# A change to a kernel

A Trainium2 kernel in Tile. Each change is traced through the code before it is run; then its result is given, and at the end why.

## The inputs

From the reference program:

~~~python
kernel_name = 'mk_perceiver_d2_seqx_r4_6a7776'
~~~

The reference program's inputs, by name, type and shape:

~~~text
x: float32 [16, 64, 256]
ctx_1024: float32 [16, 1024, 256]
L0_xattn_Wq: float32 [256, 16, 64]
L0_xattn_bq: float32 [16, 64]
L0_xattn_Wk: float32 [256, 16, 64]
L0_xattn_bk: float32 [16, 64]
L0_xattn_Wv: float32 [256, 16, 64]
L0_xattn_bv: float32 [16, 64]
L0_xattn_Wo: float32 [16, 64, 256]
L0_xattn_bo: float32 [256]
L0_attn_wq: float32 [256, 64]
L0_attn_bq: float32 [64]
L0_attn_wqc: float32 [64, 128]
L0_attn_bqc: float32 [128]
L0_attn_wqr: float32 [256, 128]
L0_attn_bqr: float32 [128]
L0_attn_wkv: float32 [256, 64]
L0_attn_bkv: float32 [64]
L0_attn_wkr: float32 [256, 128]
L0_attn_bkr: float32 [128]
L0_attn_wkc: float32 [64, 128]
L0_attn_bkc: float32 [128]
L0_attn_wv: float32 [64, 256]
L0_attn_bv: float32 [256]
L0_attn_wo: float32 [256, 256]
L0_attn_bo: float32 [256]
L0_ffn_theta: float32 [256, 256]
L0_ffn_phi: float32 [256, 256]
L0_ffn_theta_noise: float32 [256, 256]
L0_ffn_phi_noise: float32 [256, 256]
L1_xattn_gamma_x: float32 [256]
L1_xattn_beta_x: float32 [256]
L1_xattn_gamma_l: float32 [256]
L1_xattn_beta_l: float32 [256]
L1_xattn_Wq: float32 [256, 512]
L1_xattn_Wkv: float32 [256, 1024]
L1_xattn_Wo: float32 [512, 256]
L1_attn_Wq: float32 [256, 1024]
L1_attn_Wk: float32 [256, 1024]
L1_attn_Wv: float32 [256, 1024]
L1_attn_Wpost: float32 [1024, 256]
L1_ffn_Wr: float32 [256, 8]
L1_ffn_W1: float32 [8, 256, 1024]
L1_ffn_W2: float32 [8, 1024, 256]
~~~

## The kernel

This version passes the check below. Parts that the changes do not touch are left out, as marked.

~~~python
from contextlib import ExitStack
import concourse.bass as bass
import concourse.tile as tile
from concourse import mybir
from concourse.masks import make_identity
from concourse._compat import with_exitstack
F32 = mybir.dt.float32
AF = mybir.ActivationFunctionType
ALU = mybir.AluOpType
AX = mybir.AxisListType
P = 128
B, M, D = 16, 64, 256
NTOK = B * M
NT = NTOK // P
NC = D // P
N = 1024
NKT = N // P
EPS = 1e-5
MASKED = -3.0e38
TWO_PI = 6.283185307179586
ROUND = 12582912.0
C_XBQ, C_XBV = 0, 8
C_BQ, C_BKV, C_BQC, C_BKC, C_BQR, C_BQRS, C_BKR, C_BKRS = range(16, 24)
C_GL, C_BL, C_GX, C_BX = 24, 26, 28, 30
C_XBK = 32
NCOL = 48
R_XBO, R_BV, R_BO = 0, 256, 512
NROW = 768
R_XBK, R_XBQ = 0, 1024
NROWB = 2048
A_WQ, A_WKV, A_WQR, A_WQRS, A_WKR, A_WKRS = 0, 64, 128, 256, 384, 512
# ... lines 32 to 66 left out
):
    nc = tc.nc
    glob = ctx.enter_context(tc.tile_pool(name="glob", bufs=1))
    small = ctx.enter_context(tc.tile_pool(name="small", bufs=4))
    ps = ctx.enter_context(tc.tile_pool(name="ps", bufs=3, space=bass.MemoryType.PSUM))
    xs = glob.tile([P, NT, D], F32, tag="xs", name="xs")
    ident = glob.tile([P, P], F32, tag="ident", name="ident")
    cols = glob.tile([P, NCOL], F32, tag="cols", name="cols")
    eps = glob.tile([P, 1], F32, tag="eps", name="eps")
    cstat = glob.tile([P, B * NKT, 2], F32, tag="cstat", name="cstat")
    cshift, crstd = cstat[:, :, 0], cstat[:, :, 1]
    def pin(ins):
        return tc.keep_in_program_order(ins)
    in_order = []
    def matmul(*args, **kwargs):
        ins = nc.tensor.matmul(*args, **kwargs)
        return pin(ins) if in_order else ins
    def transpose(*args, **kwargs):
        ins = nc.tensor.transpose(*args, **kwargs)
        return pin(ins) if in_order else ins
    def bank(shape, name):
        return ps.tile(shape, F32, tag="p", name=name)
    def copy(n, dst, src):
        if n % 2:
            nc.scalar.copy(dst, src)
        else:
            nc.vector.tensor_copy(dst, src)
    def load_weight(pool, w, name):
        t = pool.tile([P, w.shape[0] // P, w.shape[1]], F32, tag="w", name=name)
        nc.gpsimd.dma_start(out=t, in_=w.rearrange("(c p) n -> p c n", p=P))
        return t
    def inverse_std(dst, var):
        nc.scalar.activation(dst, var, AF.Sqrt, bias=eps, scale=1.0)
        nc.vector.reciprocal(dst, dst)
    def layer_norm(pool, src, dst, key, n=NT, at=lambda ins: ins):
        st = pool.tile([P, n, 6], F32, tag="ln_st", name=f"st_{key}")
        mv = pool.tile([P, n, 2], F32, tag="ln_mv", name=f"mv_{key}")
        rstd = pool.tile([P, n], F32, tag="ln_rstd", name=f"rstd_{key}")
# ... lines 105 to 113 left out
    def turn_tile(pool, xn, key, gain=None, shift=None):
        hT = pool.tile([P, NC, P], F32, tag="hT", name=f"hT_{key}")
        pt = bank([P, NC, P], f"lnT_{key}")
        for c in range(NC):
            transpose(pt[:, c, :], xn[:, 0, c * P : (c + 1) * P], ident)
        if gain is None:
            nc.vector.tensor_copy(hT, pt)
# ... lines 121 to 128 left out
    def project_tile(dst, w, w0, m, hT):
        for c in range(NC):
            matmul(
                dst, lhsT=w[:, c, w0 : w0 + m], rhs=hT[:, c, :],
                start=(c == 0), stop=(c == NC - 1),
            )
    def soft_exp(pool, s, n, key):
        nmax = small.tile([P, 1], F32, tag="nmax", name=f"nmax_{key}")
        nc.vector.tensor_reduce(nmax, s, AX.X, ALU.max, negate=True)
        pr = pool.tile([P, n], F32, tag="pr", name=f"pr_{key}")
        total = small.tile([P, 1], F32, tag="total", name=f"total_{key}")
        nc.scalar.activation(pr, s, AF.Exp, bias=nmax, scale=1.0, accum_out=total)
        return pr, total
    def soft_norm(pr, total, key):
        inv = small.tile([P, 1], F32, tag="inv", name=f"inv_{key}")
        nc.vector.reciprocal(inv, total)
        nc.vector.tensor_scalar(pr, pr, inv, None, ALU.mult)
    wpool = ctx.enter_context(tc.tile_pool(name="wbig", bufs=4))
    stc = ExitStack()
    cpool = stc.enter_context(tc.tile_pool(name="ctx", bufs=6))
    stx = ExitStack()
    x_h = stx.enter_context(tc.tile_pool(name="x_h", bufs=2))
    early = ExitStack()
    side = early.enter_context(tc.tile_pool(name="side", bufs=1, side="right"))
    prep = ExitStack()
    sp = prep.enter_context(tc.tile_pool(name="prep", bufs=1, side="right"))
    def load_half(pool, b, h, name, t=None):
        if t is None:
            t = pool.tile([P, 4, D], F32, tag="ctx", name=f"{name}_{b}_{h}")
        nc.sync.dma_start(
            out=t,
            in_=context[b, h * 512 : (h + 1) * 512, :].rearrange("(t p) d -> p t d", p=P),
        )
        return t
    def load_ctx(b):
        return [load_half(cpool, b, h, "ctx") for h in range(2)]
# ... lines 165 to 171 left out
    wkT1 = wpool.tile([P, 8, D], F32, tag="w", name="wkT1")
# ... lines 173 to 177 left out
    rows = side.tile([P, NROW], F32, tag="rows", name="rows")
    k2 = side.tile([P, NK2], F32, tag="k2", name="k2")
    aw1 = side.tile([P, NC, 640], F32, tag="aw1", name="aw1")
    aw2 = side.tile([64, 512], F32, tag="aw2", name="aw2")
    awo = side.tile([P, NC, D], F32, tag="awo", name="awo")
    wcs = side.tile([P, NC, 2, D], F32, tag="wcs", name="f_wcs")
    wqb = side.tile([P, NC, 16], F32, tag="wqb", name="x_wqb")
    bqk = side.tile([P, 16], F32, tag="bqk", name="x_bqk")
    xn_x, hT_x = {}, {}
    def norm_x(t):
        xn_x[t] = x_h.tile([P, 1, D], F32, tag="xn_x", name=f"xn_x_{t}")
        layer_norm(x_h, xs[:, t : t + 1, :], xn_x[t], f"x_{t}", 1, pin)
    rowsb = sp.tile([P, NROWB], F32, tag="rowsb", name="rowsb")
    nc.gpsimd.dma_start(out=rowsb, in_=rowsb_in.broadcast_to([P, NROWB]))
    fw = sp.tile([P, NC, 4, D], F32, tag="fw", name="fw")
# ... lines 193 to 200 left out
    def prepare():
        def bias_weights(k):
            prod = sp.tile([P, 1024], F32, tag="prod", name=f"x_prod_{k}")
            bk_row = rowsb[:, R_XBK : R_XBK + 1024]
            other = wq1[:, k, :] if k < NC else rowsb[:, R_XBQ : R_XBQ + 1024]
            dst = wqb[:, k, :] if k < NC else bqk
            pin(nc.gpsimd.tensor_tensor(prod, other, bk_row, ALU.mult))
            pin(nc.vector.tensor_reduce(dst, prod.rearrange("p (h e) -> p h e", e=64), AX.X, ALU.add))
            nc.vector.tensor_scalar(dst, dst, 0.125, None, ALU.mult)
        def forward_weights(c):
            turns = sp.tile([P, 2, D], F32, tag="turns", name=f"f_turns_{c}")
# ... lines 212 to 236 left out
    def small_stages(t):
        v = {}
        def norm(key):
            v["xn"] = a_one.tile([P, 1, D], F32, tag="xn", name=f"xn_{key}_{t}")
            layer_norm(a_one, xs[:, t : t + 1, :], v["xn"], f"{key}_{t}", 1)
        def turn(key):
            v["hT"] = turn_tile(a_one, v["xn"], f"{key}_{t}")
        def project():
            hT = v["hT"]
# ... lines 246 to 251 left out
            cq = a_one.tile([64, P], F32, tag="cq", name=f"cq_{t}")
            ckv = a_one.tile([64, 2, 2, M], F32, tag="ckv", name=f"ckv_{t}")
# ... lines 254 to 259 left out
            qT = a_one.tile([P, 2, P], F32, tag="qT", name=f"a_qT_{t}")
            kT = a_one.tile([P, 2, P], F32, tag="kT", name=f"a_kT_{t}")
            for k, (dst, bc, bcs) in enumerate(((qT, C_BQR, C_BQRS), (kT, C_BKR, C_BKRS))):
                ta = a_one.tile([P, 2, M], F32, tag="ta", name=f"a_ta_{t}_{k}")
                tb = a_one.tile([P, 2, M], F32, tag="tb", name=f"a_tb_{t}_{k}")
# ... lines 265 to 273 left out
        def second():
# ... lines 275 to 290 left out
            vm = a_one.tile([P, 2, D], F32, tag="vm", name=f"a_vm_{t}")
# ... lines 292 to 298 left out
            v["oT"] = a_one.tile([P, 2, P], F32, tag="oT", name=f"a_oT_{t}")
        def self_scores(g):
            sc = bank([P, 8, 64], f"a_s_{t}_{g}")
            for u in range(2):
                at = slice(u * M, (u + 1) * M)
                kbd = a_one.tile([P, 8, 64], F32, tag=f"kbd{u}", name=f"a_kbd_{t}_{g}_{u}")
# ... lines 305 to 311 left out
            pr = a_two.tile([P, 8, 64], F32, tag="pr", name=f"a_pr_{t}_{g}")
            nc.vector.scalar_tensor_tensor(pr, sc, 0.25, causal, ALU.mult, ALU.add)
            mx = small.tile([P, 8], F32, tag="mx", name=f"a_mx_{t}_{g}")
            nc.vector.tensor_reduce(mx, pr, AX.X, ALU.max)
            nc.vector.tensor_tensor(
                pr, pr, mx.unsqueeze(2).broadcast_to([P, 8, 64]), ALU.subtract
            )
            nc.scalar.activation(pr, pr, AF.Exp)
            sm = small.tile([P, 8], F32, tag="sm", name=f"a_sm_{t}_{g}")
            nc.vector.tensor_reduce(sm, pr, AX.X, ALU.add)
            nc.vector.reciprocal(sm, sm)
            nc.vector.tensor_tensor(pr, pr, sm.unsqueeze(2).broadcast_to([P, 8, 64]), ALU.mult)
            v["pr", g] = pr
        def self_turn(g):
            pr = v.pop(("pr", g))
            pt = bank([P, 4, P], f"a_pt_{t}_{g}")
            for j in range(4):
                transpose(
                    pt[:, j, :], pr[:, 2 * j : 2 * j + 2, :].rearrange("p h k -> p (h k)"), ident
                )
            v["pT", g] = a_one.tile([P, 4, P], F32, tag="pT", name=f"a_pT_{t}_{g}")
            nc.scalar.copy(v["pT", g], pt)
        def self_attend(g):
            pT = v.pop(("pT", g))
            po = bank([P, P], f"a_po_{t}_{g}")
            for u in range(2):
                for j in range(4):
                    f0 = g * P + 32 * j
                    matmul(
                        po[32 * j : 32 * j + 32, 64 * u : 64 * u + 64],
                        lhsT=v["vm"][:, u, f0 : f0 + 32], rhs=pT[:, j, 64 * u : 64 * u + 64],
                        start=True, stop=True,
                    )
            nc.scalar.copy(v["oT"][:, g, :], po)
        def finish():
            pw = bank([P, D], f"a_out_{t}")
            for c in range(2):
                matmul(
                    pw, lhsT=v["oT"][:, c, :], rhs=awo[:, c, :], start=(c == 0), stop=(c == 1)
                )
            nc.vector.tensor_tensor(xs[:, t, :], pw, xs[:, t, :], ALU.add)
            nc.gpsimd.tensor_tensor(
                xs[:, t, :], xs[:, t, :], rows[:, R_BO : R_BO + D], ALU.add
            )
            norm("f")
        def forward():
            pf = bank([P, 2, D], f"f_p_{t}")
            for c in range(NC):
                matmul(
                    pf, lhsT=v["hT"][:, c, :], rhs=wcs[:, c, :, :],
                    start=(c == 0), stop=(c == NC - 1),
                )
            sq = a_one.tile([P, 2, D], F32, tag="sq", name=f"f_sq_{t}")
            nc.scalar.activation(sq, pf, AF.Square)
            nc.gpsimd.tensor_tensor(sq[:, 0, :], sq[:, 0, :], sq[:, 1, :], ALU.add)
            nc.scalar.activation(sq[:, 0, :], sq[:, 0, :], AF.Sqrt)
            nc.gpsimd.tensor_tensor(xs[:, t, :], xs[:, t, :], sq[:, 0, :], ALU.add)
        return [
            lambda: (norm("a"), turn("a")),
            project,
            second,
            lambda: self_scores(0),
            lambda: self_scores(1),
            lambda: self_turn(0),
            lambda: (self_attend(0), self_turn(1)),
            lambda: self_attend(1),
            finish,
            lambda: turn("f"),
            forward,
        ]
    st = ExitStack()
    two = st.enter_context(tc.tile_pool(name="x_two", bufs=2))
    one = st.enter_context(tc.tile_pool(name="x_one", bufs=1))
    ps_s = st.enter_context(tc.tile_pool(name="x_ps_s", bufs=2, space=bass.MemoryType.PSUM))
    ps_o = st.enter_context(tc.tile_pool(name="x_ps_o", bufs=1, space=bass.MemoryType.PSUM))
    NPAIR = 8
    NSTEP = B * NPAIR
    PER_TILE = 2 * NPAIR
    ctxT, qT, qk, kb, pT, acc, pct, oT, probs = {}, {}, {}, {}, {}, {}, {}, {}, {}
    def queries(t, g):
        if g == 0:
            qT[t] = one.tile([P, NPAIR, P], F32, tag="qT", name=f"x_qT_{t}")
        pq = bank([P, 4, P], f"x_pq_{t}_{g}")
        for j in range(4):
            i = 4 * g + j
            for c in range(NC):
                matmul(
                    pq[:, j, :], lhsT=wq1[:, c, i * P : (i + 1) * P],
                    rhs=hT_x[t][:, c, :],
                    start=(c == 0), stop=(c == NC - 1),
                )
        for j in range(4):
            i = 4 * g + j
            nc.vector.tensor_scalar(
                qT[t][:, i, :], pq[:, j, :], cols[:, C_XBQ + i : C_XBQ + i + 1], 0.125,
                ALU.add, ALU.mult,
            )
    def key_bias(t):
        kb[t] = two.tile([P, 2, NPAIR], F32, tag="kb", name=f"x_kb_{t}")
        pb = bank([P, NPAIR, 2], f"x_pb_{t}")
        for c in range(NC):
            matmul(
                pb, lhsT=hT_x[t][:, c, :], rhs=wqb[:, c, :],
                start=(c == 0), stop=(c == NC - 1),
            )
        b3 = bqk.rearrange("p (i h) -> p i h", h=2)
        for u in range(2):
            for h in range(2):
                at = slice(64 * u, 64 * u + 64)
                nc.vector.tensor_tensor(
                    kb[t][64 * h : 64 * h + 64, u, :], pb[at, :, h], b3[at, :, h], ALU.add
                )
    def absorb(t, g):
        if g == 0:
            qk[t] = two.tile([P, NC, 2, 16, M], F32, tag="qk", name=f"x_qk_{t}")
        pa = [bank([P, 2, NC, P], f"x_pa_{t}_{g}_{h}") for h in range(2)]
        for j in range(2):
            i = 2 * g + j
            for c in range(NC):
                for h in range(2):
                    r = slice(64 * h, 64 * h + 64)
                    matmul(
                        pa[h][:, j, c, :], lhsT=wkT1[r, i, c * P : (c + 1) * P],
                        rhs=qT[t][r, i, :], start=True, stop=True,
                    )
        for h in range(2):
            for j in range(2):
                i = 2 * g + j
                copy(
                    h, qk[t][:, :, :, 2 * i + h, :],
                    pa[h][:, j].rearrange("p c (u q) -> p c u q", q=M),
                )
    def turn_context(b, g):
        if g == 0:
            ctxT[b] = two.tile([P, NC, N], F32, tag="ctxT", name=f"ctxT_{b}")
        h, c = g // 2, g % 2
        src = ctx_tiles[b][h]
        pt = bank([P, 4, P], f"ctxT_{b}_{g}")
        for k in range(4):
            transpose(pt[:, k, :], src[:, k, c * P : (c + 1) * P], ident)
        copy(g, ctxT[b][:, c, h * 512 : (h + 1) * 512], pt.rearrange("p k t -> p (k t)"))
    def context_stats(b, k):
        stt = small.tile([P, 6], F32, tag="cst", name=f"cst_{b}_{k}")
        pin(nc.vector.bn_stats(stt, ctx_tiles[b][k // 4][:, k % 4, :]))
        nc.vector.bn_aggr(cstat[:, b * NKT + k, :], stt)
    def scores(s):
        b, i = divmod(s, NPAIR)
        t, u = divmod(b, 2)
        sc = ps_s.tile([P, N], F32, tag="s", name=f"x_s_{s}")
        for n in range(2):
            for c in range(NC):
                matmul(
                    sc[:, n * 512 : (n + 1) * 512],
                    lhsT=qk[t][:, c, u, 2 * i : 2 * i + 2, :].rearrange("p h q -> p (h q)"),
                    rhs=ctxT[b][:, c, n * 512 : (n + 1) * 512],
                    start=(c == 0), stop=(c == NC - 1),
                )
        nmax = small.tile([P, 1], F32, tag="nmax", name=f"nmax_x_{s}")
        nc.vector.tensor_reduce(nmax, sc, AX.X, ALU.max, negate=True)
        add = kb[t][:, u, i : i + 1]
        shift = small.tile([P, 1], F32, tag="shift", name=f"shift_x_{s}")
        nc.vector.scalar_tensor_tensor(shift, nmax, add, add, ALU.subtract, ALU.add)
        pr = two.tile([P, N], F32, tag="pr", name=f"pr_x_{s}")
        total = small.tile([P, 1], F32, tag="total", name=f"total_x_{s}")
        nc.scalar.activation(pr, sc, AF.Exp, bias=shift, scale=1.0, accum_out=total)
        probs[s] = pr, total
    def turn_probs(s):
        pr, total = probs.pop(s)
        soft_norm(pr, total, f"x_{s}")
        w, j = divmod(s, 2)
        if j == 0:
            pT[w] = two.tile([P, NKT, 2, P], F32, tag="pT", name=f"x_pT_{w}")
        for h in range(2):
            pt = bank([P, 4, P], f"x_pt_{s}_{h}")
            for k in range(4):
                kk = 4 * h + k
                transpose(pt[:, k, :], pr[:, kk * P : (kk + 1) * P], ident)
            copy(h, pT[w][:, 4 * h : 4 * h + 4, j, :], pt)
    def gather(w, c):
        b, j = divmod(w, NPAIR // 2)
        t, u = divmod(b, 2)
        if u == 0 and j == 0 and c == 0:
            pct[t] = one.tile([P, NC, 16, P], F32, tag="pct", name=f"x_pct_{t}")
        if c == 0:
            acc[w] = ps_o.tile([P, NC, 4, M], F32, tag="o", name=f"x_po_{w}")
        for k in range(NKT):
            matmul(
                acc[w][:, c], lhsT=ctx_tiles[b][k // 4][:, k % 4, c * P : (c + 1) * P],
                rhs=pT[w][:, k], start=(k == 0), stop=(k == NKT - 1),
            )
        if c == NC - 1:
            nc.scalar.copy(
                pct[t][:, :, 4 * j : 4 * j + 4, u * M : (u + 1) * M], acc.pop(w)
            )
            del pT[w]
    def values(t, g):
        if g == 0:
            oT[t] = one.tile([P, NPAIR, P], F32, tag="oT", name=f"x_oT_{t}")
        pv = bank([P, 4, P], f"x_pv_{t}_{g}")
        for j in range(4):
            i = 4 * g + j
            for c in range(NC):
                for h in range(2):
                    e0 = i * P + 64 * h
                    matmul(
                        pv[64 * h : 64 * h + 64, j, :], lhsT=wv1[:, c, e0 : e0 + 64],
                        rhs=pct[t][:, c, 2 * i + h, :],
                        start=(c == 0), stop=(c == NC - 1),
                    )
        bv = cols[:, C_XBV + 4 * g : C_XBV + 4 * g + 4]
        nc.vector.tensor_tensor(
            oT[t][:, 4 * g : 4 * g + 4, :], pv, bv.unsqueeze(2).broadcast_to([P, 4, P]), ALU.add
        )
    def output(t):
        po = bank([P, D], f"x_out_{t}")
        for i in range(NPAIR):
            matmul(
                po, lhsT=oT[t][:, i, :], rhs=wo1[:, i, :],
                start=(i == 0), stop=(i == NPAIR - 1),
            )
        nc.vector.tensor_tensor(xs[:, t, :], po, xs[:, t, :], ALU.add)
        nc.gpsimd.tensor_tensor(
            xs[:, t, :], xs[:, t, :], rows[:, R_XBO : R_XBO + D], ALU.add
        )
    def first_bias(g):
        if g == 0:
            kb[0] = two.tile([P, 2, NPAIR], F32, tag="kb", name="x_kb_0")
        i0 = 4 * g
        pb = bank([P, 4, 2], f"x_pb_0_{g}")
        for j in range(4):
            at = C_XBK + 2 * (i0 + j)
            matmul(
                pb[:, j, :], lhsT=qT[0][:, i0 + j, :], rhs=cols[:, at : at + 2],
                start=True, stop=True,
            )
        for u in range(2):
            for h in range(2):
                nc.vector.tensor_copy(
                    kb[0][64 * h : 64 * h + 64, u, i0 : i0 + 4], pb[64 * u : 64 * u + 64, :, h]
                )
    norm_x(0)
    hT_x[0] = turn_tile(x_h, xn_x.pop(0), "x_0")
    queries(0, 0)
    for g in range(4):
        turn_context(0, g)
    absorb(0, 0)
    absorb(0, 1)
    first_bias(0)
    scores(0)
    queries(0, 1)
    pieces = prepare()
    for s in range(NSTEP):
        b, i = divmod(s, NPAIR)
        t, at = divmod(s, PER_TILE)
        if i == 2 and b + 2 < B:
            ctx_tiles[b + 2] = load_ctx(b + 2)
        if s == NSTEP - PER_TILE + 2:
            wkv4 = load_weight(wpool, l_wkv, "wkv4")
            wqo4 = wpool.tile([P, NC, 1024], F32, tag="w", name="wqo4")
            nc.gpsimd.dma_start(
                out=wqo4[:, 0, :].rearrange("p (c n) -> p c n", c=NC),
                in_=l_wq.rearrange("(c p) n -> p c n", p=P),
            )
            nc.gpsimd.dma_start(
                out=wqo4[:, 1, :].rearrange("p (c n) -> p c n", n=D),
                in_=l_wo.rearrange("(c p) n -> p c n", p=P),
            )
            raw = {hh: load_half(cpool, hh // 2, hh % 2, "l_ctx") for hh in range(2)}
        if s == NSTEP - 6:
            raw[2] = load_half(cpool, 1, 0, "l_ctx")
            inverse_std(crstd, crstd)
            nc.vector.scalar_tensor_tensor(
                cshift, cshift, -1.0, crstd, ALU.mult, ALU.mult
            )
        if s + 1 < NSTEP:
            scores(s + 1)
        turn_probs(s)
        if s >= 2:
            gather((s - 2) // 2, s % 2)
        if b + 1 < B and i % 2 == 0:
            turn_context(b + 1, i // 2)
        if b == 0:
            context_stats(0, i)
        if b + 1 < B:
            for k in (i,) if b else range(2 * i - 8, 2 * i - 6) if i >= 4 else ():
                context_stats(b + 1, k)
        if s < 2:
            absorb(0, 2 + s)
        if s == 1:
            first_bias(1)
        if t and at in (2, 3):
            values(t - 1, at - 2)
        if t and at == 4:
            output(t - 1)
            assert not pieces
            if t == 1:
                prep.close()
                a_one = early.enter_context(tc.tile_pool(name="a_one", bufs=1, side="right"))
                a_two = early.enter_context(tc.tile_pool(name="a_two", bufs=2, side="right"))
            pieces = small_stages(t - 1)
        elif pieces and s > 1:
            pieces.pop(0)()
        if t + 1 < NT:
            if at == 5:
                norm_x(t + 1)
                hT_x[t + 1] = turn_tile(x_h, xn_x.pop(t + 1), f"x_{t + 1}")
            elif at in (7, 8):
                queries(t + 1, at - 7)
            elif at == 9:
                key_bias(t + 1)
            elif 10 <= at < 14:
                absorb(t + 1, at - 10)
    assert not pieces
    for c in range(NC):
        gather(NSTEP // 2 - 1, c)
    for g in range(2):
        values(NT - 1, g)
    output(NT - 1)
    pieces = small_stages(NT - 1)
    st.close()
    stx.close()
    with ExitStack() as st:
        one = st.enter_context(tc.tile_pool(name="l_one", bufs=1))
        two = st.enter_context(tc.tile_pool(name="l_two", bufs=2))
        prp = st.enter_context(tc.tile_pool(name="l_pr", bufs=3))
        kp = st.enter_context(tc.tile_pool(name="l_k", bufs=10))
        ps_s = st.enter_context(tc.tile_pool(name="l_ps_s", bufs=2, space=bass.MemoryType.PSUM))
        ps_o = st.enter_context(tc.tile_pool(name="l_ps_o", bufs=1, space=bass.MemoryType.PSUM))
        NPAIR = 4
        NSTEP = B * NPAIR
        NHALF = 2 * B
        PER_TILE = 2 * NPAIR
        in_order.append(True)
        k4 = wpool.tile([P, 2, N], F32, tag="w", name="k4")
        nc.sync.dma_start(out=k4, in_=k4_in.rearrange("p (u n) -> p u n", u=2))
        spare = wpool.tile([P, 2, 4, D], F32, tag="w", name="l_ctx_spare")
        wq4 = wqo4[:, 0, :].rearrange("p (c n) -> p c n", c=NC)
        wo4 = wqo4[:, 1, :].rearrange("p (c n) -> p c n", n=D)
        eps2 = one.tile([P, 1], F32, tag="eps2", name="l_eps2")
        nc.gpsimd.memset(eps2, EPS * EPS)
        blx = one.tile([P, NC], F32, tag="blx", name="l_blx")
# ... lines 653 to 655 left out
        cnT, kT, qT, vlat, pT, pct, oT, probs = ({} for _ in range(8))
        xn, hT = {}, {}
        def fetch(hh):
            if hh not in raw and hh < NHALF:
                b, h = divmod(hh, 2)
                raw[hh] = load_half(cpool, b, h, "l_ctx", spare[:, 0] if hh % 7 == 3 else None)
        def normalise(qq):
            hh, g = divmod(qq, 2)
            if hh >= NHALF:
                return
            for k in (2 * g, 2 * g + 1):
                at = 4 * hh + k
                nc.scalar.activation(
                    raw[hh][:, k, :], raw[hh][:, k, :], AF.Identity,
                    bias=cshift[:, at : at + 1], scale=crstd[:, at : at + 1],
                )
        def turn_context(qq):
# ... lines 673 to 675 left out
            if g == 0:
                cnT[hh] = two.tile([P, NC, 512], F32, tag="cnT", name=f"l_cnT_{hh}")
# ... lines 678 to 689 left out
        bkv = one.tile([P, 8], F32, tag="bkv", name="l_bkv")
        def shifts():
            pb = bank([P, 8], "l_pb")
            for i in range(8):
                for c in range(NC):
                    matmul(
                        pb[:, i : i + 1], lhsT=wkv4[:, c, i * P : (i + 1) * P],
                        rhs=cols[:, C_BX + c : C_BX + c + 1],
                        start=(c == 0), stop=(c == NC - 1),
                    )
            nc.vector.tensor_copy(bkv, pb)
        def keys(kk):
# ... lines 702 to 706 left out
            for i in (2 * g, 2 * g + 1):
                kr2 = kT[b, i, n] = kp.tile([P, 512], F32, tag="kT", name=f"l_kT_{b}_{i}_{n}")
# ... lines 709 to 714 left out
                kr = two.tile([P, 512], F32, tag="kr", name=f"l_kr_{kk}_{i}")
                nc.scalar.activation(kr, pk, AF.Identity, bias=bkv[:, i : i + 1])
                ks = two.tile([P, 512], F32, tag="ks", name=f"l_ks_{kk}_{i}")
# ... lines 718 to 726 left out
        def latent_stats(t):
            st6 = two.tile([P, 6], F32, tag="ln_st", name=f"st_l_{t}")
            mv_l[t] = two.tile([P, 2], F32, tag="ln_mv", name=f"mv_l_{t}")
            nc.vector.bn_stats(st6, xs[:, t, :])
            nc.vector.bn_aggr(mv_l[t], st6)
        def latents(t):
            rstd = two.tile([P, 1], F32, tag="ln_rstd", name=f"rstd_l_{t}")
            mv = mv_l.pop(t)
            nc.scalar.activation(rstd, mv[:, 1:2], AF.Sqrt, bias=eps2, scale=1.0 + EPS)
            nc.vector.reciprocal(rstd, rstd)
            xn[t] = one.tile([P, D], F32, tag="xn", name=f"l_xn_{t}")
            nc.vector.tensor_scalar(
                xn[t], xs[:, t, :], mv[:, 0:1], rstd, ALU.subtract, ALU.mult
            )
        def turn_latents(t):
            pt = bank([P, NC, P], f"lnT_l_{t}")
            for c in range(NC):
                transpose(pt[:, c, :], xn[t][:, c * P : (c + 1) * P], ident)
            hT[t] = one.tile([P, 2, NC, P], F32, tag="hT", name=f"hT_l_{t}")
            for k in range(2):
                for c in range(NC):
                    nc.scalar.activation(
                        hT[t][:, k, c, :], pt[:, c, :], AF.Identity,
                        bias=cols[:, C_BL + c : C_BL + c + 1] if k == 0 else blx[:, c : c + 1],
                        scale=cols[:, C_GL + c : C_GL + c + 1],
                    )
        klat = one.tile([P, NPAIR, 2, P], F32, tag="klat", name="l_klat")
        nc.gpsimd.memset(klat, 0.0)
        def queries(t):
            qT[t] = two.tile([P, NPAIR, P], F32, tag="qT", name=f"l_qT_{t}")
# ... lines 757 to 770 left out
        def latent_values(t):
            vlat[t] = one.tile([P, 512], F32, tag="vlat", name=f"l_vlat_{t}")
            pv = bank([P, 512], f"l_pvl_{t}")
            for c in range(NC):
                matmul(
                    pv, lhsT=hT[t][:, 1, c, :], rhs=wkv4[:, c, 512:1024],
                    start=(c == 0), stop=(c == NC - 1),
                )
            nc.scalar.copy(vlat[t], pv)
        plat = spare[:, 1].rearrange("p t d -> p (t d)").rearrange("p (h q) -> p h q", q=P)
        nc.gpsimd.memset(plat, 0.0)
        def scores(w):
# ... lines 783 to 785 left out
            sc = [ps_s.tile([P, N], F32, tag="s", name=f"l_s_{w}_{h}") for h in range(2)]
# ... lines 787 to 801 left out
            nmaxl = small.tile([P, 2], F32, tag="nmaxl", name=f"nmaxl_l_{w}")
            nc.vector.tensor_reduce(nmaxl, sl, AX.X, ALU.max, negate=True)
            total = small.tile([P, 4], F32, tag="total4", name=f"total_l_{w}")
            prl = two.tile([P, 2, M], F32, tag="prl", name=f"prl_l_{w}")
            probs[w] = sc, sl, nmaxl, [], prl, total
        def soften(w, h):
            sc, sl, nmaxl, pr, prl, total = probs[w]
            nmax = small.tile([P, 1], F32, tag="nmax2", name=f"nmax_l_{w}_{h}")
            nc.vector.tensor_reduce(nmax, sc[h], AX.X, ALU.max, negate=True)
            nc.vector.tensor_tensor(nmax, nmax, nmaxl[:, h : h + 1], ALU.min)
            pr.append(prp.tile([P, N], F32, tag="pr", name=f"pr_l_{w}_{h}"))
# ... lines 813 to 819 left out
        def turn_probs(s):
            w, h = divmod(s, 2)
            b, g = divmod(w, 2)
            t, u = divmod(b, 2)
            sc, sl, nmaxl, pr, prl, total = probs[w]
            inv = total[:, 2 * h : 2 * h + 1]
            nc.vector.tensor_tensor(inv, inv, total[:, 2 * h + 1 : 2 * h + 2], ALU.add)
            nc.vector.reciprocal(inv, inv)
            if h == 0:
                pT[w] = two.tile([P, NKT, 2, P], F32, tag="pT", name=f"l_pT_{w}")
            nc.vector.tensor_scalar(pr[h], pr[h], inv, None, ALU.mult)
            nc.vector.tensor_scalar(prl[:, h, :], prl[:, h, :], inv, None, ALU.mult)
            for e in range(2):
                pt = bank([P, 4, P], f"l_ptp_{s}_{e}")
                for k in range(4):
                    kk = 4 * e + k
                    transpose(pt[:, k, :], pr[h][:, kk * P : (kk + 1) * P], ident)
                copy(e, pT[w][:, 4 * e : 4 * e + 4, h, :], pt)
# ... lines 838 to 853 left out
        sums = ps_o.tile([P, NC, 4, M], F32, tag="o", name="l_po")
        def gather(w, c):
            b, g = divmod(w, 2)
            t, u = divmod(b, 2)
            if w % 4 == 0 and c == 0:
                pct[t] = one.tile([P, NC, 8, P], F32, tag="pct", name=f"l_pct_{t}")
# ... lines 860 to 872 left out
        def values(t):
            oT[t] = one.tile([P, NPAIR, P], F32, tag="oT", name=f"l_oT_{t}")
# ... lines 875 to 890 left out
        def output(t):
            po = bank([P, D], f"l_out_{t}")
            for i in range(NPAIR):
                matmul(
                    po, lhsT=oT[t][:, i, :], rhs=wo4[:, i, :],
                    start=(i == 0), stop=(i == NPAIR - 1),
                )
            nc.vector.tensor_tensor(xs[:, t, :], po, xs[:, t, :], ALU.add)
        SELF_AT = [(8, 9), (10,), (11,), (12,), (0,), (1, 2), (3, 4), (5, 6, 7)]
        SELF_EARLY = (8, 11)
# ... lines 901 to 903 left out
        def self_pools():
            wp = ws.enter_context(tc.tile_pool(name="s_w", bufs=4, side="right"))
            sw["pool"] = ws.enter_context(tc.tile_pool(name="s_one", bufs=1, side="right"))
            sw["ps"] = ps_s
            for name, w in (("q", s_wq), ("k", s_wk), ("v", s_wv), ("o", s_wo)):
                sw[name] = load_weight(wp, w, f"w{name}5")
        def self_steps(s, early):
            t, at = divmod(s, PER_TILE)
            t -= 1 if at >= 4 else 2
            for n in SELF_AT[at]:
                if t >= 0 and (n in SELF_EARLY) == early:
                    self_pieces(t)[n]()
        def self_pieces(t):
            if t not in selves:
                selves[t] = make_self_pieces(t, sw["pool"])
            return selves[t]
        def make_self_pieces(t, pool):
            NPAIR = 8
            v = {}
            def tile_of(shape, tag, name):
                return pool.tile(shape, F32, tag=tag, name=f"s_{name}_{t}")
            def norm():
                v["xn"] = tile_of([P, 1, D], "xn", "xn")
                layer_norm(pool, xs[:, t : t + 1, :], v["xn"], f"s_{t}", 1)
            def turn():
                v["hT"] = turn_tile(pool, v["xn"], f"s_{t}")
            def heads(key, g):
                if g == 0:
                    v[key] = tile_of([P, NPAIR, P], f"{key}T", f"{key}T")
                pq = bank([P, 4, P], f"s_p{key}_{t}_{g}")
                for j in range(4):
                    project_tile(pq[:, j, :], sw[key], (4 * g + j) * P, P, v["hT"])
                dst = v[key][:, 4 * g : 4 * g + 4, :]
                if key == "q":
                    nc.scalar.mul(dst, pq, 0.125)
                else:
                    nc.vector.tensor_copy(dst, pq)
            def self_values(j):
                if j == 0:
                    v["v"] = tile_of([P, 1024], "v", "v")
                pv = bank([P, 512], f"s_pv_{t}_{j}")
                for c in range(NC):
                    matmul(
                        pv, lhsT=v["hT"][:, c, :], rhs=sw["v"][:, c, j * 512 : (j + 1) * 512],
                        start=(c == 0), stop=(c == NC - 1),
                    )
                copy(1 - j, v["v"][:, j * 512 : (j + 1) * 512], pv)
            def self_scores():
                sc = sw["ps"].tile([P, 2, 4, 2, M], F32, tag="s", name=f"s_s_{t}")
# ... lines 953 to 963 left out
                for h in range(2):
                    s3 = sc[:, h].rearrange("p g u k -> p (g u) k")
                    mx = small.tile([P, 8], F32, tag="mx", name=f"s_mx_{t}_{h}")
                    nc.vector.tensor_reduce(mx, s3, AX.X, ALU.max)
                    pr = v["pr", h] = tile_of([P, 8, M], f"pr{h}", f"pr{h}")
# ... lines 969 to 972 left out
                    sm = small.tile([P, 8], F32, tag="sm", name=f"s_sm_{t}_{h}")
# ... lines 974 to 978 left out
            def self_turn(h):
                if h == 0:
                    v["pT"] = tile_of([P, 2, 4, P], "qT", "pT")
                pt = bank([P, 4, P], f"s_pt_{t}_{h}")
                for g in range(4):
                    transpose(
                        pt[:, g, :], v["pr", h][:, 2 * g : 2 * g + 2, :].rearrange("p u k -> p (u k)"),
                        ident,
                    )
                copy(h, v["pT"][:, h], pt)
            def self_attend():
                po = sw["ps"].tile([P, 2, NPAIR, M], F32, tag="s", name=f"s_po_{t}")
# ... lines 991 to 995 left out
                            matmul(
                                po[64 * h : 64 * h + 64, u, i, :], lhsT=v["v"][r, e0 : e0 + M],
                                rhs=v["pT"][r, h, i // 2, (i % 2) * M : (i % 2) * M + M],
                                start=True, stop=True,
                            )
                v["oT"] = tile_of([P, NPAIR, P], "kT", "oT")
                for u in range(2):
                    nc.scalar.activation(v["oT"][:, :, u * M : (u + 1) * M], po[:, u], AF.Gelu)
            def self_output():
                po = bank([P, D], f"s_out_{t}")
                for i in range(NPAIR):
                    matmul(
                        po, lhsT=v["oT"][:, i, :], rhs=sw["o"][:, i, :],
                        start=(i == 0), stop=(i == NPAIR - 1),
                    )
                nc.vector.tensor_tensor(v["xn"][:, 0, :], po, v["xn"][:, 0, :], ALU.add)
                nc.gpsimd.tensor_tensor(xs[:, t, :], xs[:, t, :], v["xn"][:, 0, :], ALU.add)
            return [
                norm, turn,
                lambda: heads("q", 0), lambda: heads("k", 0),
                lambda: heads("q", 1), lambda: heads("k", 1),
                lambda: self_values(0), lambda: self_values(1),
                self_scores,
                lambda: self_turn(0), lambda: self_turn(1),
                self_attend, self_output,
            ]
        def issue_one():
            if pieces:
                pieces.pop(0)()
        fetch(3)
        latent_stats(0)
        latents(0)
        for qq in range(4):
            normalise(qq)
        shifts()
        for qq in range(2):
            turn_context(qq)
        issue_one()
        turn_latents(0)
        for qq in range(2, 4):
            turn_context(qq)
        queries(0)
        for qq in range(4, 7):
            normalise(qq)
        keys(0)
        keys(2)
        issue_one()
        scores(0)
        soften(0, 0)
        keys(1)
        issue_one()
        turn_context(4)
        turn_context(5)
        keys(3)
        issue_one()
        turn_context(6)
        keys(4)
        issue_one()
        for s in range(NSTEP):
            t, at = divmod(s, PER_TILE)
            if s % 2 == 0:
                fetch((s + 8) // 2)
            elif s + 1 < NSTEP:
                scores((s + 1) // 2)
            turn_probs(s)
            self_steps(s, early=True)
            if s + 1 < NSTEP:
                soften((s + 1) // 2, (s + 1) % 2)
            normalise(s + 7)
            if s >= 2:
                gather((s - 2) // 2, s % 2)
            keys(s + 5)
            turn_context(s + 7)
            if pieces:
                issue_one()
                if not pieces:
                    early.close()
                    self_pools()
            if t and at == 2:
                values(t - 1)
            if s % 2 == 0 and s:
                turn_latent_probs(s // 2 - 1)
            if at == 3:
                latent_values(t)
            if t and at == 3:
                output(t - 1)
            self_steps(s, early=False)
            if t + 1 < NT:
                if at == 2:
                    latent_stats(t + 1)
                elif at == 3:
                    latents(t + 1)
                elif at == 4:
                    turn_latents(t + 1)
                elif at == 5:
                    queries(t + 1)
        assert not pieces
        for c in range(NC):
            gather(NSTEP // 2 - 1, c)
        turn_latent_probs(NSTEP // 2 - 1)
        values(NT - 1)
        output(NT - 1)
    stc.close()
    NE, FF = m_w1.shape[0], m_w1.shape[2]
    NF = FF // P
    CAP = NTOK // NE
    assert CAP == P
    def load_expert(e):
        return load_weight(wpool, m_w1[e], f"w1_{e}"), load_weight(wpool, m_w2[e], f"w2_{e}")
    with ExitStack() as st:
        one = st.enter_context(tc.tile_pool(name="m_one", bufs=1))
        two = st.enter_context(tc.tile_pool(name="m_two", bufs=2))
        k6 = one.tile([P, NK6], F32, tag="k6", name="k6")
        nc.sync.dma_start(out=k6, in_=k6_in)
        wr = one.tile([P, NC, NE], F32, tag="wr", name="wr")
        nc.sync.dma_start(out=wr, in_=m_wr.rearrange("(c p) n -> p c n", p=P))
        experts = {e: load_expert(e) for e in range(2)}
        ones = one.tile([P, P], F32, tag="ones", name="ones")
        nc.gpsimd.memset(ones, 1.0)
        xn = one.tile([P, NT, D], F32, tag="xn", name="xn6")
        pl = one.tile([P, NT, NE], F32, tag="logits", name="m_logits")
        def route_norm(t):
            layer_norm(two, xs[:, t : t + 1, :], xn[:, t : t + 1, :], f"m_{t}", 1)
        def route(t):
            hm = turn_tile(two, xn[:, t : t + 1, :], f"m_{t}")
            pr = bank([P, NE], f"m_logits_{t}")
            for c in range(NC):
                matmul(
                    pr, lhsT=hm[:, c, :], rhs=wr[:, c, :], start=(c == 0), stop=(c == NC - 1)
                )
            nc.vector.tensor_copy(pl[:, t, :], pr)
        with ExitStack() as tail:
            ps_s = tail.enter_context(tc.tile_pool(name="s_ps", bufs=2, space=bass.MemoryType.PSUM))
            sw["ps"] = ps_s
            sp = tail.enter_context(tc.tile_pool(name="s_last", bufs=1))
            before, last = self_pieces(NT - 2), make_self_pieces(NT - 1, sp)
            last[0]()
            before[8]()
            last[1]()
            for n in (2, 3):
                last[n]()
            before[9]()
            for n in (4, 5):
                last[n]()
            before[10]()
            last[6]()
            before[11]()
            last[7]()
            last[8]()
            before[12]()
            for t in range(NT - 2):
                route_norm(t)
                route(t)
                if t == 2:
                    last[9]()
                if t == 4:
                    last[10]()
            last[11]()
            route_norm(NT - 2)
            route(NT - 2)
            last[12]()
        ws.close()
        route_norm(NT - 1)
        route(NT - 1)
        one = st.enter_context(tc.tile_pool(name="m_big", bufs=1))
        def each(ap):
            return ap.unsqueeze(2).broadcast_to([P, NT, NE])
        red = one.tile([P, NT], F32, tag="red", name="m_red")
        prob = one.tile([P, NT, NE], F32, tag="prob", name="m_prob")
        top = one.tile([P, NT], F32, tag="top", name="m_top")
        hot = one.tile([P, NT, NE], F32, tag="hot", name="m_hot")
        nc.vector.tensor_reduce(red, pl, AX.X, ALU.max)
        nc.vector.tensor_tensor(prob, pl, each(red), ALU.subtract)
        nc.scalar.activation(prob, prob, AF.Exp)
        nc.vector.tensor_reduce(red, prob, AX.X, ALU.add)
        nc.vector.reciprocal(red, red)
        nc.vector.tensor_tensor(prob, prob, each(red), ALU.mult)
        nc.vector.tensor_reduce(top, prob, AX.X, ALU.max)
        nc.vector.tensor_tensor(hot, prob, each(top), ALU.is_equal)
        desc = k6[:, K6_DESC : K6_DESC + NE].unsqueeze(1).broadcast_to([P, NT, NE])
        nc.vector.tensor_tensor(hot, hot, desc, ALU.mult)
        nc.vector.tensor_reduce(red, hot, AX.X, ALU.max)
        nc.vector.tensor_tensor(hot, desc, each(red), ALU.is_equal)
        flat = hot.rearrange("p t e -> p (t e)")
        pr = bank([P, NT, NE], "m_rank")
        matmul(pr, lhsT=k6[:, K6_TRI : K6_TRI + P], rhs=flat, start=True, stop=True)
        pn = bank([P, NT, NE], "m_count")
        matmul(pn, lhsT=ones, rhs=flat, start=True, stop=True)
        before = one.tile([P, NT, NE], F32, tag="before", name="m_before")
        slot = one.tile([P, NT, NE], F32, tag="slot", name="m_slot")
        nc.vector.memset(before[:, 0, :], 0.0)
        for t in range(1, NT):
            nc.vector.tensor_tensor(before[:, t, :], pn[:, t - 1, :], before[:, t - 1, :], ALU.add)
        nc.vector.tensor_tensor(slot, pr, before, ALU.add)
        nc.vector.scalar_tensor_tensor(
            slot.rearrange("p t e -> p (t e)"), slot.rearrange("p t e -> p (t e)"), 1.0, flat,
            ALU.add, ALU.mult,
        )
        nc.vector.tensor_scalar(slot, slot, 1.0, None, ALU.subtract)
        send = one.tile([P, NT, NE, P], F32, tag="send", name="m_send")
        for t in range(NT):
            nc.vector.tensor_tensor(
                send[:, t], slot[:, t, :].unsqueeze(2).broadcast_to([P, NE, P]),
                k6[:, K6_IOTA : K6_IOTA + P].unsqueeze(1).broadcast_to([P, NE, P]), ALU.is_equal,
            )
        slotT = one.tile([NE, NTOK], F32, tag="slotT", name="m_slotT")
        for n in range(2):
            pt = bank([NE, 4, P], f"m_st_{n}")
            for k in range(4):
                transpose(pt[:, k, :], slot[:, 4 * n + k, :], ident)
            copy(n, slotT[:, n * 512 : (n + 1) * 512], pt.rearrange("p k t -> p (k t)"))
        back = one.tile([P, NE, NTOK], F32, tag="back", name="m_back")
        xe = one.tile([P, NC, NE, P], F32, tag="xe", name="m_xe")
        for g in range(2):
            for c in range(NC):
                px = bank([P, 4, P], f"m_px_{g}_{c}")
                for t in range(NT):
                    matmul(
                        px, lhsT=xn[:, t, c * P : (c + 1) * P], rhs=send[:, t, 4 * g : 4 * g + 4, :],
                        start=(t == 0), stop=(t == NT - 1),
                    )
                nc.scalar.copy(xe[:, c, 4 * g : 4 * g + 4, :], px)
        ye = one.tile([P, NE, D], F32, tag="ye", name="m_ye")
        for e in range(NE):
            w1, w2 = experts.pop(e)
            h = two.tile([P, NF, P], F32, tag="h", name=f"m_h_{e}")
            for g in range(NF // 4):
                ph = bank([P, 4, P], f"m_ph_{e}_{g}")
                for k in range(4):
                    f0 = (4 * g + k) * P
                    for c in range(NC):
                        matmul(
                            ph[:, k, :], lhsT=w1[:, c, f0 : f0 + P], rhs=xe[:, c, e, :],
                            start=(c == 0), stop=(c == NC - 1),
                        )
                nc.scalar.activation(h[:, 4 * g : 4 * g + 4, :], ph, AF.Relu)
            for n in range(2):
                pb = bank([P, 512], f"m_pb_{e}_{n}")
                matmul(
                    pb, lhsT=k6[0:NE, K6_SEL + e * P : K6_SEL + (e + 1) * P],
                    rhs=slotT[:, n * 512 : (n + 1) * 512], start=True, stop=True,
                )
                nc.vector.tensor_scalar(
                    back[:, e, n * 512 : (n + 1) * 512], pb, k6[:, K6_COL : K6_COL + 1], None,
                    ALU.is_equal,
                )
            py = bank([P, D], f"m_py_{e}")
            for f in range(NF):
                matmul(
                    py, lhsT=h[:, f, :], rhs=w2[:, f, :], start=(f == 0), stop=(f == NF - 1)
                )
            nc.vector.tensor_copy(ye[:, e, :], py)
            if e + 2 < NE:
                experts[e + 2] = load_expert(e + 2)
        for t in range(NT):
            pz = bank([P, D], f"m_pz_{t}")
            for e in range(NE):
                matmul(
                    pz, lhsT=back[:, e, t * P : (t + 1) * P], rhs=ye[:, e, :],
                    start=(e == 0), stop=(e == NE - 1),
                )
            res = two.tile([P, D], F32, tag="res", name=f"m_res_{t}")
            nc.vector.scalar_tensor_tensor(
                res, pz, top[:, t : t + 1], xs[:, t, :], ALU.mult, ALU.add
            )
            nc.sync.dma_start(out=out[t * P : (t + 1) * P, :], in_=res)
def _constants(np):
    f = np.float32
    def rope(length, dim):
        inv = f(1.0) / f(10000.0) ** (np.arange(0, dim, 2, dtype=f) / f(dim))
        freqs = np.arange(length, dtype=f)[:, None] * inv[None, :]
        emb = np.concatenate([freqs, freqs], axis=-1)
        sign = np.where(np.arange(dim) < dim // 2, f(-1.0), f(1.0))
        return np.cos(emb).astype(f), (np.sin(emb) * sign).astype(f)
    row, feat = np.arange(P), np.arange(D)
    k2 = np.zeros((P, NK2), f)
    cos, sin = rope(M, P)
    k2[:, K2_COS : K2_COS + 64] = cos.T
    k2[:, K2_SIN : K2_SIN + 64] = sin.T
    k2[:, K2_CAUSAL : K2_CAUSAL + 64] = np.where(
        np.arange(M)[None, :] <= row[:, None] % M, f(0.0), f(MASKED)
    )
    k2[:, K2_HEAD : K2_HEAD + 8] = row[:, None] // 16 == np.arange(8)[None, :]
    k2[:, K2_HALF : K2_HALF + D] = (feat[None, :] // 16) % 2 == row[:, None] // 64
    k4 = np.concatenate([np.concatenate([a.T, a.T], axis=0) for a in rope(N, 64)], axis=1)
    k6 = np.zeros((P, NK6), f)
    k6[:, K6_TRI : K6_TRI + P] = row[:, None] < row[None, :]
    k6[:, K6_IOTA : K6_IOTA + P] = row[None, :]
    k6[:, K6_COL] = row
    k6[:, K6_DESC : K6_DESC + 8] = 8 - np.arange(8)
    for e in range(8):
        k6[e, K6_SEL + e * P : K6_SEL + (e + 1) * P] = 1.0
    return k2, np.ascontiguousarray(k4), k6
def _layout(np, a):
    def columns(v, n):
        v = np.reshape(v, (-1,))
        return v.reshape(n, -1).T
    def tall(v):
        c = np.zeros((P, 1), np.float32)
        c[: v.size, 0] = v
        return c
    def swapped(w):
        return np.concatenate([w[..., P // 2 :], w[..., : P // 2]], axis=-1)
    bk = np.zeros((P, 8, 2), np.float32)
    for h in range(2):
        bk[64 * h : 64 * h + 64, :, h] = a["L0_xattn_bk"].reshape(8, 2, 64)[:, h, :].T
    cols = np.concatenate(
        [
            columns(a["L0_xattn_bq"], 8),
            columns(a["L0_xattn_bv"], 8),
            tall(a["L0_attn_bq"]),
            tall(a["L0_attn_bkv"]),
            tall(a["L0_attn_bqc"]),
            tall(a["L0_attn_bkc"]),
            tall(a["L0_attn_bqr"]),
            tall(swapped(a["L0_attn_bqr"])),
            tall(a["L0_attn_bkr"]),
            tall(swapped(a["L0_attn_bkr"])),
            columns(a["L1_xattn_gamma_l"], 2),
            columns(a["L1_xattn_beta_l"], 2),
            columns(a["L1_xattn_gamma_x"], 2),
            columns(a["L1_xattn_beta_x"], 2),
            bk.reshape(P, 16),
        ],
        axis=1,
    )
    rows = np.concatenate(
        [
            a["L0_xattn_bo"],
            a["L0_attn_bv"],
            a["L0_attn_bo"],
# ... lines 1327 to 1377 left out
def kernel(**inputs):
# ... lines 1379 to 1385 left out
    for name, a in _layout(_np, {k: _np.asarray(v) for k, v in inputs.items()}):
        a = _np.ascontiguousarray(a)
        arrays[f"in_{name}_dram"] = a
        args.append(
            nc.dram_tensor(
# ... lines 1391 to 1393 left out
    out = nc.dram_tensor("out_0_dram", (NTOK, D), F32, kind="ExternalOutput").ap()
# ... lines 1395 to 1399 left out
~~~

## The check

Each version is built for the chip and then run in the instruction-level simulator with its race detector on. The run must end, and the outputs must be finite and agree with the reference within bounds. A version can fail by a data race, a semaphore race, a deadlock, NaN or inf, wrong values, a read of memory that it has not written, or a refusal by the build. The simulator fills memory that was never written with NaN and refuses most reads of bytes that still belong to an earlier tile. Tile gives a tile its slot at its first write; tiles of one tag take their slots in the order in which the code first writes them, while other ready work may be reordered; a deadlock over slots is found when the kernel is built.

## Change 1, to the kernel above

~~~diff
--- before.py
+++ after.py
@@ -478,6 +478,13 @@
     def turn_probs(s):
         pr, total = probs.pop(s)
         soft_norm(pr, total, f"x_{s}")
+        if s == 5:
+            uu = two.tile([P, N], F32, tag="pr", name="uu")
+            nc.vector.transpose(uu, pr)
+            pr2 = two.tile([P, N], F32, tag="pr", name="pr2")
+            nc.vector.transpose(pr2.rearrange("p (a k s) -> p k a s", a=4, s=32), uu.rearrange("p (k a s) -> p k a s", a=4, s=32))
+            pr = two.tile([P, N], F32, tag="pr", name="pr3")
+            nc.vector.tensor_copy(pr.rearrange("p (k a s) -> p k a s", a=4, s=32), pr2.rearrange("p (a k s) -> p k a s", a=4, s=32))
         w, j = divmod(s, 2)
         if j == 0:
             pT[w] = two.tile([P, NKT, 2, P], F32, tag="pT", name=f"x_pT_{w}")
~~~

### Trace

1. There is one hunk, in the first `turn_probs`. Under `if s == 5` it adds three tiles `uu`, `pr2`, `pr3`, all [128, 1024] F32 from pool `two` (`x_two`, bufs=2) under tag `"pr"`. It also adds two `nc.vector.transpose` and one `nc.vector.tensor_copy`, and rebinds `pr`. It touches no PSUM tile and no explicit semaphore, and the slot size stays 4096 bytes per partition. The second `turn_probs`, in the last cross attention, is a separate function and is untouched.

2. Index arithmetic of the rearrangements. With a=4 and s=32, 1024 columns give k=8. `uu` is viewed as (k a s) and `pr2` as (a k s), both ordered p, k, a, s, so the shapes are [128, 8, 4, 32] on both sides. VectorE transposes independent 32x32 blocks. The first call turns each block in place, and the second turns it back and stores block (k, a) at position (a, k). The copy then reads (a, k) and writes (k, a), so `pr3` would equal the normalised `pr`. Partition blocks stay where they are, so the values close as unchanged.

3. Operands. All are SBUF, F32 and on VectorE, each with one tensor input starting at partition 0, so neither a PSUM write rule nor the two-quadrant rule is involved. The Trainium skill's VectorE page gives the 32x32 block form with an SBUF destination. It does not say whether a 4-byte dtype or a three-dimensional free pattern is refused there. No refusal can be asserted from the printed lines.

4. Who writes each name before its first read? `uu` is fully written before the second transpose reads it, `pr2` covers all 1024 columns before the copy, and `pr3` is fully written before `transpose(pt[:, k, :], pr[:, kk * P ...])` reads it. `total` is used only in `soft_norm`, before the hunk. No unwritten read arises here.

5. Slots of tag `"pr"`, first trips. The prologue calls `scores(0)`, so pr_x_0 takes slot 0. Trip s=0 calls `scores(1)`, giving pr_x_1 slot 1, then `turn_probs(0)` makes the last reads of pr_x_0. Trip s=1 calls `scores(2)`, and pr_x_2 reuses slot 0 once those reads end. Two slots therefore carry one tile being turned and one tile written ahead.

6. Trip s=4: `scores(5)` gives pr_x_5 slot 1, and `turn_probs(4)` frees slot 0. Trip s=5: `if s + 1 < NSTEP: scores(s + 1)` runs first, and its `nc.scalar.activation(pr, sc, AF.Exp, ...)` first writes pr_x_6 in slot 0. Only then does `turn_probs(5)` pop pr_x_5. Both slots are now held.

7. Can `uu` get a slot? Its first write is `nc.vector.transpose(uu, pr)`, whose source is pr_x_5. A tile is released only after all its accessors, and this same instruction is an accessor of pr_x_5. Slot 1 can be freed only after the instruction has run, yet the instruction would need slot 1 in order to run. That route is closed.

8. Could slot 0 be freed early by reordering work on pr_x_6? Its readers are `soft_norm` and the eight PE transposes of `turn_probs(6)`. Those transposes write `bank` tiles x_pt_6_0 and x_pt_6_1, tag `"p"`, which are first written after x_pt_5_0 and x_pt_5_1 in code order. The transpose into x_pt_5_0 reads `pr3`, which needs `pr2`, which needs `uu`. So pr_x_6 waits on `uu`, and `uu` waits on pr_x_6.

9. Could pr_x_6 be placed after `uu` instead, leaving slot 0 for it? Tiles of one tag are first written in code order, and pr_x_6's Exp precedes the transpose into `uu`. Even with slot 0 free for `uu`, `pr2` would be the next claimant. The order rule closes this escape. Part of the preparation work is left out, but the printed chain needs none of it.

10. Remaining trips. At s=6 and later the branch is off, and `pT[2]` at s=5 (w=2, j=1) already exists from s=4, so tag `"pT"` adds nothing. For s=0 to 4 behaviour is as before. `probs[5]` is popped once, so bookkeeping is sound.

11. Weighing. The arithmetic restores the same values and no access is left unordered. The certain fault is the slot cycle: three extra tiles are asked of a two-slot tag whose slots hold pr_x_5, read by the very write that needs a slot, and pr_x_6, whose readers stand behind `pr3`. It holds on every schedule and precedes simulation. The forecast is that the build reports a deadlock; a builder objection to the transpose operands is the smaller alternative.

Verdict before the run: it deadlocks (chance of passing: 3 in 100).

### Result

The version deadlocked.

~~~text
DeadlockException: Deadlock detected!
Tile ctx_3_0_820 (needed by I-821, InstDMACopy from kernel.py::158) is waiting for a slot of tag 'ctx' of pool 'ctx' (bufs=6); all of that tag's slots are held by ctx_0_0_93, ctx_0_1_95, ctx_1_0_101, ctx_1_1_103, ctx_2_0_360, ctx_2_1_362.
Tile wkv4_7223 (needed by I-7224, InstDMACopy from kernel.py::96) is waiting for a slot of tag 'w' of pool 'wbig' (bufs=4); all of that tag's slots are held by wkT1_97, wo1_119, wq1_91, wv1_117.
Tile uu_529 (needed by I-530, InstStreamTranspose from kernel.py::483) is waiting for a slot of tag 'pr' of pool 'x_two' (bufs=2); all of that tag's slots are held by pr_x_5_467, pr_x_6_523.
Tile x_s_9_713 (needed by I-714, InstMatmult from kernel.py::82) is waiting for a slot of tag 's' of pool 'x_ps_s' (bufs=2); all of that tag's slots are held by x_s_7_590, x_s_8_653.
If the tiles on a line above must be live at the same time, raise bufs= for their tag or give some of them another tag.
  line 1402, in kernel: with _tile.TileContext(nc) as tc:
~~~

## Trying a fix

Steps 7 and 8 found this fault: uu_529 needs one of the two slots (bufs=2) of tag 'pr' in x_two, held by pr_x_5_467, its own source, and pr_x_6_523. The ctx, w and s lines likely stand behind it. The three tiles need slots elsewhere.

~~~diff
--- before.py
+++ after.py
@@ -480,9 +480,9 @@
         soft_norm(pr, total, f"x_{s}")
         if s == 5:
-            uu = two.tile([P, N], F32, tag="pr", name="uu")
+            uu = one.tile([P, N], F32, tag="oT", name="uu")
             nc.vector.transpose(uu, pr)
-            pr2 = two.tile([P, N], F32, tag="pr", name="pr2")
+            pr2 = one.tile([P, N], F32, tag="qT", name="pr2")
             nc.vector.transpose(pr2.rearrange("p (a k s) -> p k a s", a=4, s=32), uu.rearrange("p (k a s) -> p k a s", a=4, s=32))
-            pr = two.tile([P, N], F32, tag="pr", name="pr3")
+            pr = one.tile([P, N], F32, tag="oT", name="pr3")
             nc.vector.tensor_copy(pr.rearrange("p (k a s) -> p k a s", a=4, s=32), pr2.rearrange("p (a k s) -> p k a s", a=4, s=32))
         w, j = divmod(s, 2)
~~~

At s=5 tag oT is unused until values(0, 0) at s=18, and qT[0] was last read by absorb(0, 3) at s=1, before queries(1, 0) at s=7. Both slots hold 4096 bytes per partition, so no space is added. pr3 waits only for the read of uu, which no later tile blocks. The remaining risk is how the check treats the rearranged operands of the second transpose, never yet simulated; a pass is likely. Chance of passing: 87 in 100.

The patched version passed the check.

The run confirms that slots outside tag `"pr"` cure the deadlock, with both transposes and the copy kept; the patched version was not run on a chip. It adds waits for later tiles: `queries(1, 0)` takes the `"qT"` slot after `pr2` is read, and `values(0, 0)` takes the `"oT"` slot after `pr3` is read. The forecast's "qT[0] was last read by absorb(0, 3)" is false: `first_bias(1)` reads `qT[0]` after it at s=1, still before `pr2`. That the other message lines stand behind `uu` was marked likely; they are gone too.

## Why change 1 failed

The rule comes from the stated check: a tile gets its slot at its first write, and tiles of one tag are first written in code order. A slot whose release depends on that same write cannot serve it. Before the change, each write of a `"pr"` tile in `scores` read only PSUM and small operands, and the older tile's readers needed no further `"pr"` slot.

On a chip. The build stops while the instructions are being ordered, so no program exists and nothing reaches a chip.

The trace in hindsight. The forecast was right; steps 6 to 8 decided it and hold. Step 9's remark that `pr2` "would be the next claimant" adds no obstacle: with a slot free for `uu`, pr_x_5 would be released after the first transpose, and `pr2` could take its place. The code-order rule in that step carries the argument. Step 3's doubt about the transpose operands was left open by the deadlock. The patched version answers it for the check: the plain and the rearranged F32 transpose were both built and simulated, and the outputs agreed, as step 2's index arithmetic expects. The trace named no second fault, and none showed.

To carry over. When a change adds tiles under an existing tag, list which tiles hold that tag's slots at the new tile's first write, including one written ahead by a pipelined loop. Then check whether at least one holder can be released without that write having run.
